# A change to a kernel

A Trainium2 kernel in raw Bass. Each change is traced through the code before it is run; then its result is given, and at the end why.

## The inputs

From the reference program:

~~~python
kernel_name = 'mk_gnn_resnorm_d4_gnn_r16_01fff4'
~~~

The reference program's inputs, by name, type and shape:

~~~text
x: float32 [6250, 128]
src: int32 [100000]
dst: int32 [100000]
edge_attr_3: float32 [100000, 3]
edge_weight: float32 [100000]
L0_gnn_W_att_w: float32 [128, 128]
L0_gnn_W_att_b: float32 [128]
L0_gnn_W1_w: float32 [128, 128]
L0_gnn_W1_b: float32 [128]
L0_gnn_W2_w: float32 [128, 128]
L0_gnn_W2_b: float32 [128]
L0_gnn_a: float32 [256, 1]
L1_gnn_Wq: float32 [128, 128]
L1_gnn_Wk: float32 [128, 128]
L1_gnn_Wv: float32 [128, 128]
L1_gnn_We: float32 [3, 4]
L1_gnn_Wo: float32 [128, 128]
L1_gnn_bo: float32 [128]
L1_gnn_Wm: float32 [256, 128]
L1_gnn_bm: float32 [128]
L2_gnn_We1: float32 [256, 64]
L2_gnn_be1: float32 [64]
L2_gnn_We2: float32 [64, 64]
L2_gnn_be2: float32 [64]
L2_gnn_Wn1: float32 [192, 128]
L2_gnn_bn1: float32 [128]
L2_gnn_Wn2: float32 [128, 128]
L2_gnn_bn2: float32 [128]
L3_gnn_W1: float32 [128, 128]
L3_gnn_b1: float32 [128]
L3_gnn_W2: float32 [128, 128]
L3_gnn_b2: float32 [128]
~~~

## The kernel

This version passes the check below. Parts that the changes do not touch are left out, as marked.

~~~python
import concourse.bass as bass
from concourse import mybir
from contextlib import ExitStack
F32 = mybir.dt.float32
BF16 = mybir.dt.bfloat16
I32 = mybir.dt.int32
U32 = mybir.dt.uint32
ALU = mybir.AluOpType
ACT = mybir.ActivationFunctionType
AX = mybir.AxisListType
P = 128
D = 128
N, E = 6250, 100000
ET = -(-E // P)
BT = 4
NT = -(-N // (P * BT)) * BT
NB = NT // BT
NP = NT * P
G = 4
RING = 4
USED = -(-N // P)
STEPS = -(-(ET + USED - 1) // (G * RING)) * G * RING
GROUPS = STEPS // G
ITERS = GROUPS // RING
SB = -(-STEPS // P)
COLS = SB * P
CG = 8
CRING = 12
CSLOTS = CG * CRING
CSTEP_GROUPS = STEPS // CG
# ... lines 31 to 36 stand in the diff
PAD_DST = 1 << 20
SORT = 8 * P
SORT_TILES = SORT
KEY_TOP = 1 << 30
KEY_BITS = 13
KEY_PAD = 511.75
SCALE = float(HD) ** -0.5
# ... lines 44 to 46 left out
    def __init__(self, eng, sem, base=0):
        self.eng, self.sem, self.base, self.n = eng, sem, base, 0
# ... lines 49 to 51 left out
    def wait(self):
        self.eng.wait_ge(self.sem, self.base + self.n)
# ... lines 54 to 63 left out
def build(nc, x, edge_i, edge_f, W_att_w, W_att_b, W1_w, W1_b, W2_w, W2_b, a_vec,
# ... lines 65 to 67 left out
    with ctx:
# ... lines 69 to 71 left out
        def sem(name, early_only=True):
            if early_only and early_sems is not None:
                early_sems.append(early.enter_context(nc.semaphore(name)))
                return early_sems[-1]
            return ctx.enter_context(nc.semaphore(name))
        def dram(name, shape):
            return nc.dram_tensor(name, shape, F32, kind="Internal").ap()
        t0 = dram("table_attention", [NP, 2 * D])
        t1 = dram("table_key_value", [NP, 2 * D])
        t2 = dram("table_edge_mlp", [NP, EH])
        rel2_dram = nc.dram_tensor("rel2_dram", [COLS * P], BF16, kind="Internal").ap()
        t3 = dram("table_gcn1", [NP, D])
        t4 = dram("table_gcn2", [NP, D])
        sorted_dram = dram("sorted_dram", [SORT_TILES, P])
        step2_slot_dram = nc.dram_tensor("step2_slot_dram", [COLS], I32, kind="Internal").ap()
        step2_node_dram = nc.dram_tensor("step2_node_dram", [COLS], I32, kind="Internal").ap()
        step_need_dram = nc.dram_tensor("step_need_dram", [COLS], I32, kind="Internal").ap()
        step2_need_dram = nc.dram_tensor("step2_need_dram", [COLS], I32, kind="Internal").ap()
        rel1_dram = nc.dram_tensor("rel1_dram", [COLS * P], BF16, kind="Internal").ap()
        step_slot_dram = nc.dram_tensor("step_slot_dram", [COLS], I32, kind="Internal").ap()
        step_node_dram = nc.dram_tensor("step_node_dram", [COLS], I32, kind="Internal").ap()
        xs = sb("x_nodes", [P, NT, D])
        acc_all = sb("acc", [P, NT + CG - BT, AW])
        acc = acc_all[:, 0:NT, :]
        tab = sb("tab", [P, NT, AW])
        arena = sb("arena", [P, NT * 3 * D // 2 + RING * G * 2 * D])
# ... lines 98 to 104 stand in the diff
        rel_rows = arena[:, LOOK2 + CSLOTS * EH:LOOK2 + CSLOTS * EH + 2 * CG * P].bitcast(BF16).rearrange("p (k e) -> p k e", k=2)
        src_t = sb("src_t", [P, COLS], I32)
        dst_score = look[:, :, :].rearrange("p t c -> p (t c)")
        dis = sb("dis", [P, NT])
        neg_max = sb("neg_max", [P, NT + G - 1])
        src_i = sb("src_i", [P, COLS], I32)
        rel = sb("rel", [P, COLS])
        ew = sb("ew", [P, COLS])
        key = sb("key", [P, SORT])
        step_node = sb("step_node", [1, COLS], I32)
        idx_now = sb("idx_now", [P, CSLOTS], I32)
        rel_now = sb("rel_now", [P, CSLOTS])
        ew_now = sb("ew_now", [P, RING * CG])
        bias_now = sb("bias_now", [P, RING, G * H])
        hot = sb("hot", [P, RING, G, P], BF16)
# ... lines 120 to 123 left out
        small = sb("small", [P, RING, 8 * G])
        junk = sb("junk", [P, 2, G * D])
        put_i = sb("put_i", [P, RING, G], I32)
        iota_i = sb("iota_i", [P, P], I32)
# ... lines 128 to 182 left out
        tabf = tab[:, :, :].rearrange("p t c -> p (t c)")
# ... lines 184 to 196 left out
        at = [0]
        def tab_rows(words, rows=P):
            at[0] += words
            return tabf[0:rows, at[0] - words:at[0]]
# ... lines 201 to 203 left out
        step2_slot, step2_offset, step2_node = (tab_rows(STEPS, 1).bitcast(I32) for _ in range(3))
        step2_need = tab_rows(CSTEP_GROUPS, 1).bitcast(I32)
        keep = NT * 3 * EH // 2
        assert at[0] <= keep
        rel2 = tabf[:, keep:keep + COLS]
        dst2_t = tabf[:, keep + COLS:keep + 2 * COLS].bitcast(I32)
        pair = [ctx.enter_context(nc.psum_tensor(f"pair{n}", [P, 1024], F32)) for n in range(4)]
        bank = [pair[n // 2][:, (n % 2) * 512:(n % 2 + 1) * 512] for n in range(8)]
        tile_rows = ringf[:, 0:2 * COLS].bitcast(I32).rearrange("p (b e r) -> p b e r", b=SB, e=2)
        tile_rows_f = ringf[:, 2 * COLS:3 * COLS]
        pad_key = tile_rows_f.rearrange("p (b r) -> p b r", b=SB)
        sort_a = hot[:, :, :, :].rearrange("p a b c -> p (a b c)").bitcast(F32)
# ... lines 216 to 219 left out
        pre_now = hot[:, :, :, :].rearrange("p a b c -> p (a b c)").bitcast(F32).rearrange("p (k u f) -> p k u f", k=2, u=CG)
        hotT8 = hotT[:, :, :].rearrange("p a b -> p (a b)").rearrange("p (k e) -> p k e", k=2)
        s2 = wide[:, :, :, :].rearrange("p a b c -> p (a b c)")[:, P:P + 2 * CG * EH].rearrange("p (k e) -> p k e", k=2)
        zeros2 = wide[0:1, :, :, :].rearrange("p a b c -> p (a b c)")[:, P + 2 * CG * EH:2 * P + 3 * CG * EH].bitcast(BF16)[:, 0:512]
        hot8 = hotf[:, :, :, :].rearrange("p a b c -> p (a b c)").rearrange("p (k u e) -> p k u e", k=2, u=CG)
        step_slot = hot[:, :, :, :].rearrange("p a b c -> p (a b c)").bitcast(I32)[0:1, 0:STEPS]
# ... lines 226 to 231 stand in the diff
        gathered = [sem(f"gathered{g}", False) for g in range(RING)]
        conv_gathered = [sem(f"conv_gathered{g}", False) for g in range(CRING)]
        conv_count = [0] * CRING
        slots_out = sem("slots_out", False)
# ... lines 236 to 240 left out
        node_out, steps_got, keys_done, tiles_done = sem("node_out"), sem("steps_got"), sem("keys_done"), sem("tiles_done")
# ... lines 242 to 247 left out
        tiles_kept = sem("tiles_kept")
# ... lines 249 to 253 left out
        rel1_b = junk[:, 1, :].bitcast(BF16)[:, 0:COLS].rearrange("p (b e) -> p b e", b=SB)
        NW = [0]
        EARLY = 4
        with nc.Block() as block:
            @block.sync
            def _(sp):
                with nc.allow_non_contiguous_dma(reason="last dst of each tile, columns of biases"):
                    sp.dma_start(last_i[:, :], edge_i[:, 2 * P - 1:2 * P].rearrange("t one -> one t")).then_inc(loaded_dst, 16)
# ... lines 262 to 264 left out
                    def row(dst, vec):
# ... lines 266 to 269 left out
                    for b in range(SB):
                        n = min(P, ET - b * P)
                        sp.dma_start(tile_rows[0:n, b, :, :].rearrange("p e r -> p (e r)"), edge_i[b * P:b * P + n, :]).then_inc(loaded_tiles, 16)
# ... lines 273 to 305 left out
                    sp.dma_start(step_node[:, :], step_node_dram.rearrange("(one s) -> one s", one=1)).then_inc(node_in, 16)
                    sp.wait_ge(slots_done, 1)
                    sp.dma_start(step_slot_dram.rearrange("(b p) -> p b", p=P), slot_i[:, :]).then_inc(slots_out, 16)
                    sp.dma_start(step_need_dram.rearrange("(b p) -> p b", p=P), need_i[:, :]).then_inc(slots_out, 16)
# ... lines 310 to 324 left out
            def _(pool):
                q_.iota(iota_i[:, :], pattern=[[1, P]], base=0, channel_multiplier=0).then_inc(iota_made, 1)
                q_.iota(part_i[:, :], pattern=[[P, SB]], base=0, channel_multiplier=1).then_inc(iota_made, 1)
                q_.iota(src_i[0:1, 0:ET], pattern=[[1, ET]], base=0, channel_multiplier=0).then_inc(iota_made, 1)
# ... lines 329 to 338 left out
                pool.wait_ge(keys_done, 1)
                for b in range(SB):
                    at = bass.IndirectOffsetOnAxis(ap=put_i[:, :, :].rearrange("p a b -> p (a b)")[:, b:b + 1].bitcast(U32), axis=0)
                    q_.indirect_dma_start(got_i[:, b, :], None, edge_i, at).then_inc(steps_got, 16)
# ... lines 343 to 348 left out
            def _(dve):
# ... lines 350 to 360 left out
                ch(v.tensor_copy(kv_row[:, :], src_i[0:1, 0:ET]))
                dve.wait_ge(loaded_dst, 16)
                ch(v.tensor_scalar(out=last_i[:, :], in0=last_i[:, :], scalar1=7, scalar2=None, op0=ALU.logical_shift_right))
                ch.wait()
                ch(v.tensor_copy(junk[0:1, :, :].rearrange("p a b -> p (a b)")[:, 0:ET], last_i[:, :]))
                ch(v.tensor_copy(iota_b[:, :], iota[:, :]))
                ch.wait()
                v.tensor_add(kv_row[:, :], kv_row[:, :], junk[0:1, :, :].rearrange("p a b -> p (a b)")[:, 0:ET]).then_inc(tile_row_done, 1)
# ... lines 369 to 372 left out
                ch(v.tensor_copy(keys[:, 512:ET], bank[1][:, 0:ET - 512]))
                ch.wait()
                for b in range(SB):
                    ch(v.scalar_tensor_tensor(out=tabf[:, b * ET:(b + 1) * ET], in0=keys[:, :], scalar=part[:, b:b + 1],
                                              in1=one_row[:, :], op0=ALU.is_lt, op1=ALU.mult,
                                              accum_out=small[:, 0, b:b + 1]))
                ch.wait()
                ch(v.tensor_scalar(out=small[:, 1, 0:SB], in0=small[:, 0, 0:SB], scalar1=float(ET - 1), scalar2=None, op0=ALU.min))
                ch.wait()
# ... lines 382 to 396 stand in the diff
                ch(v.memset(b0[:, D + 2:AW], 0.0))
                ch(v.memset(w0[:, D:AW], 0.0))
                ch.wait()
                dve.wait_ge(w_T, 1)
                ch(v.tensor_copy(w0[:, 0:D], bank[4][:, 0:D]))
# ... lines 402 to 407 left out
                dve.sem_inc(w0_made, 1)
                dve.wait_ge(loaded_tiles, 16 * SB)
                v.tensor_copy(tile_rows_f.rearrange("p (b r) -> p b r", b=SB), tile_rows[:, :, 0, :]).then_inc(tiles_ready, 1)
                ch.wait()
                ch(v.tensor_scalar(out=small[:, 0, 0:SB], in0=small[:, 2, 0:SB], scalar1=float(NT - 1), scalar2=None, op0=ALU.min))
                ch.wait()
# ... lines 414 to 421 stand in the diff
                ch(v.tensor_scalar(out=pad_key, in0=tile_rows[:, :, 1, :], scalar1=float(1 << KEY_BITS), scalar2=KEY_PAD, op0=ALU.is_ge, op1=ALU.mult))
                ch(v.tensor_copy(sign_i[:, :], part[:, 0:1]))
                ch(v.memset(key[:, COLS:SORT], KEY_PAD))
                ch(v.tensor_scalar(out=part1[:, :], in0=part[:, :], scalar1=1.0, scalar2=None, op0=ALU.add))
                ch.wait()
# ... lines 427 to 429 left out
                ch(v.tensor_tensor(out=key[:, 0:COLS], in0=key[:, 0:COLS], in1=tile_rows_f, op=ALU.max))
# ... lines 431 to 434 left out
                ch(v.tensor_scalar(out=sign[:, 0:1], in0=sign[:, 1:2], scalar1=-2.0, scalar2=1.0, op0=ALU.mult, op1=ALU.add))
# ... lines 436 to 491 left out
            def _(pe):
                pe.wait_ge(tile_row_done, 1)
                t_.matmul(bank[0][:, 0:512], ones[0:1, :], kv_row[:, 0:512], start=True, stop=True)
                t_.matmul(bank[1][:, 0:ET - 512], ones[0:1, :], kv_row[:, 512:ET], start=True, stop=True).then_inc(keys_T, 1)
# ... lines 496 to 536 left out
                pe.wait_ge(tiles_kept, 1)
# ... lines 538 to 547 left out
            def _(act):
                def turned(b):
                    act.wait_ge(x_T, b + 1)
                    if b >= 2:
                        act.wait_ge(score_mm, b - 1)
                    s_.copy(rT[:, b % 2, :], bank[4][:, :]).then_inc(xT_kept, 1)
                turned(0)
                for b in range(NB):
                    if b + 1 < NB:
                        turned(b + 1)
                    act.wait_ge(score_mm, b + 1)
                    s_.activation(dst_score[:, b * BT * P:(b + 1) * BT * P], bank[7][:, :], ACT.Identity, bias=wad[:, 1:2]).then_inc(score_kept, 1)
# ... lines 560 to 565 left out
        def place(k, g, placed, *columns):
            for now, every in columns + ((idx_now, src_i),):
                last = s_.copy(now[:, g * G:(g + 1) * G], every[:, bass.ds(k * G, G)])
            last.then_inc(placed, 1)
        def gather(pool, i, g, past, table, width, placed):
            k = i * RING + g
            pool.wait_ge(placed, k + 1)
# ... lines 573 to 575 left out
            pool.sem_inc(rounds, 1)
            for u in range(G):
                slot = g * G + u
                q_.indirect_dma_start(ring[:, slot, 0:width], None, table, bass.IndirectOffsetOnAxis(
                    ap=idx_now[:, slot:slot + 1].bitcast(U32), axis=0)).then_inc(gathered[g], 16)
# ... lines 581 to 597 left out
        def norm_stats(ch, y, var):
            ch.eng.sem_inc(rounds, 1)
# ... lines 600 to 602 left out
            ch.eng.sem_inc(rounds, 1)
# ... lines 604 to 620 left out
        l0_placed, l0_logit, l0_wide, l0_sum, l0_v, l0_p = (
            sem(f"l0_{n}") for n in ("placed", "logit", "wide", "sum", "vector", "prob"))
# ... lines 623 to 636 left out
        with nc.Block() as block:
            @block.vector
            def _(dve):
                regs = node_regs(dve, "l0_node", RING)
                now_at = [0]
                def sorting():
# ... lines 643 to 662 left out
                    def turn():
                        ch.wait()
                        turned.append((now_at[0], now, then))
                        dve.sem_inc(sort_rows, 1)
# ... lines 667 to 744 left out
                    v.tensor_tensor(out=then.rearrange("q (b p) -> q b p", **by_block), in0=last_i.rearrange("q (b p) -> q b p", **by_block),
                                    in1=iota[:, 1:1 + SORT // P].unsqueeze(2).to_broadcast([P, SORT // P, P]), op=ALU.add).then_inc(sort_last, 1)
# ... lines 747 to 763 left out
                    v.tensor_copy(put_i[:, :, :].rearrange("p a b -> p (a b)")[:, 0:SB], e).then_inc(sort_steps, 1)
# ... lines 765 to 800 left out
                    dve.sem_inc(sort_rel, 1)
# ... lines 802 to 808 left out
                def step(i, g, past, left):
                    k = i * RING + g
                    ch = Chain(dve, l0_v, 2 * k)
                    add = back(*later(i, g, -3)) if past >= 3 else lambda u: None
# ... lines 813 to 832 left out
                def back(i, g):
                    k = i * RING + g
                    nodes = nodes_of(dve, regs, g)
                    def add(u):
# ... lines 837 to 852 left out
                dve.sem_inc(l0_acc[G - 1], 2)
                load_nodes(dve, regs, 0, 0)
                unrolled(step_and_load)
                for g in range(RING - 3, RING):
                    add = back(ITERS - 1, g)
# ... lines 858 to 861 left out
            def _(pool):
                pool.wait_ge(t0_out[0], 16 * ((NB + 1) // 2))
                pool.wait_ge(t0_out[1], 16 * (NB // 2))
                for g in range(RING):
                    gather(pool, 0, g, g, t0, D + 2, l0_placed)
                with pool.Fori(1, ITERS - 3) as i:
                    for g in range(RING):
                        gather(pool, i, g, RING, t0, D + 2, l0_placed)
                pool.wait_ge(sort_steps, 1)
                pool.wait_ge(sort_written, 16)
                for b in range(SB):
                    at = bass.IndirectOffsetOnAxis(ap=put_i[:, :, :].rearrange("p a b -> p (a b)")[:, b:b + 1].bitcast(U32), axis=0)
                    q_.indirect_dma_start(key[:, b * P:(b + 1) * P], None, sorted_dram, at).then_inc(sort_got, 16)
                for k in range(LOOKED_UP, GROUPS):
                    gather(pool, k // RING, k % RING, RING, t0, D + 2, l0_placed)
            @block.sync
            def _(sp):
                sp.wait_ge(sort_rows, len(turned))
                sp.dma_start(sorted_dram.rearrange("(p t) e -> p (t e)", p=P), turned[-1][1]).then_inc(sort_written, 16)
                with nc.allow_non_contiguous_dma(reason="step tables"):
                    sp.wait_ge(sort_nodes, 1)
                    sp.dma_start(step2_node_dram.rearrange("(b p) -> p b", p=P), part_i[:, :]).then_inc(sort_out, 16)
                    sp.wait_ge(sort_slots, 1)
                    sp.dma_start(step2_slot_dram.rearrange("(b p) -> p b", p=P), slot_i[:, :]).then_inc(sort_out, 16)
                    sp.dma_start(step2_need_dram.rearrange("(b p) -> p b", p=P), need_i[:, :]).then_inc(sort_out, 16)
                sp.wait_ge(sort_rows_out, 1)
                sp.dma_start(rel2_dram.rearrange("(b p e) -> p b e", p=P, b=SB), rel_out.rearrange("p (b e) -> p b e", b=SB)).then_inc(sort_out, 16)
                sp.wait_ge(sort_out, 64)
            @block.scalar
            def _(act):
# ... lines 892 to 896 left out
                def step(i, g, past, left):
                    k = i * RING + g
                    act.wait_ge(l0_logit, k + 1)
                    s_.activation(small[:, g, 0:G], lg[:, g, 1, 0:G], ACT.Exp).then_inc(l0_p, 1)
# ... lines 901 to 915 left out
            def _(pe):
# ... lines 917 to 929 left out
                def step(i, g, past, left):
# ... lines 931 to 966 left out
        with nc.Block() as block:
            @block.vector
            def _(dve):
                ch = Chain(dve, n1_v)
                def front(b):
# ... lines 972 to 980 left out
                    v.tensor_tensor(out=n1C[b % 3], in0=n1A[b % 2], in1=xs[:, four(b), :], op=ALU.add).then_inc(n1_c, 1)
# ... lines 982 to 999 left out
                def mixed(b):
# ... lines 1001 to 1003 left out
                    v.tensor_tensor(out=flat(n1Y), in0=bank[1 + 5 * (b % 2)][:, :], in1=flat(n1C[b % 3]), op=ALU.add).then_inc(n1_mixed, 1)
# ... lines 1005 to 1127 left out
            def _(pool):
                pool.wait_ge(n1_hn, NB)
                q_.memset(acc_all[:, :, :], 0.0)
            @block.sync
            def _(sp):
                for b in range(NB):
                    sp.wait_ge(n1_kv_kept, b + 1)
                    sp.dma_start(t1.rearrange("(t p) c -> p t c", p=P)[:, four(b), :],
                                 n1KV[b % 2].rearrange("p (t c) -> p t c", t=BT)).then_inc(t1_out[b % 2], 16)
                sp.wait_ge(t1_out[0], 16 * ((NB + 1) // 2))
                sp.wait_ge(t1_out[1], 16 * (NB // 2))
# ... lines 1139 to 1145 left out
        with nc.Block() as block:
            @block.gpsimd
            def _(pool):
                pool.wait_ge(t1_out[0], 16 * ((NB + 1) // 2))
                pool.wait_ge(t1_out[1], 16 * (NB // 2))
                edge_rounds(pool, lambda i, g, past, left: gather(pool, i, g, past, t1, 2 * D, l1_placed))
            @block.sync
            def _(sp):
                def rows(k, n):
                    sp.dma_start(rel1_rows[:, n, :], rel1_dram[bass.ds(k * G * P, 2 * G * P)].partition_broadcast(P)).then_inc(l1_rel_in[n], 16)
                for n in range(2):
                    rows(2 * n, n)
                with sp.Fori(1, ITERS) as i:
                    for n in range(2):
                        sp.wait_ge(l1_hotT, i * RING + 2 * n - 2)
                        rows(i * RING + 2 * n, n)
            @block.scalar
            def _(act):
# ... lines 1164 to 1183 left out
                def weights(i, g):
# ... lines 1185 to 1187 left out
                    s_.activation(small[:, g, 2:3], small[:, (g - 1) % RING, 1:2], ACT.Exp, scale=-1.0,
                                  bias=small[:, g, 1:2]).then_inc(l1_p, 1)
                def step(i, g, past, left):
# ... lines 1191 to 1208 left out
            def _(pe):
# ... lines 1210 to 1218 left out
                def summed(i, g):
# ... lines 1220 to 1226 left out
                def step(i, g, past, left):
# ... lines 1228 to 1233 left out
                    t_.matmul(MB[:, 0:P], small[:, g, 0:1].to_broadcast([P, P]), ident[:, :], start=True, stop=True).then_inc(l1_gmB, 1)
# ... lines 1235 to 1239 left out
            def _(dve):
                regs = node_regs(dve, "l1_node")
                L1 = 5
                def add(i, g, u, nodes):
# ... lines 1244 to 1249 left out
                    else:
# ... lines 1251 to 1253 left out
                        v.scalar_tensor_tensor(out=here, in0=here, scalar=small[:, g, 2:3], in1=new,
                                               op0=ALU.mult, op1=ALU.add).then_inc(l1_acc[0], 1)
# ... lines 1256 to 1267 left out
                def step(i, g, past, left):
# ... lines 1269 to 1286 left out
                    v.reduce_max(small[:, g, 0:1], lg[:, g, 1, :], axis=AX.X).then_inc(l1_gm, 1)
# ... lines 1288 to 1303 left out
                dve.sem_inc(l1_acc[G - 1], 2)
                v.memset(small[:, RING - 1, 1:2], BIG).then_inc(l1_v, 1)
# ... lines 1306 to 1317 left out
            def _(sp):
                for used in early_sems[0::4]:
                    sp.sem_clear(used)
            @block.scalar
            def _(act):
                for used in early_sems[1::4]:
                    act.sem_clear(used)
            @block.vector
            def _(dve):
                for used in early_sems[2::4]:
                    dve.sem_clear(used)
            @block.tensor
            def _(pe):
                for used in early_sems[3::4]:
                    pe.sem_clear(used)
# ... lines 1333 to 1350 left out
        with nc.Block() as block:
            @block.vector
            def _(dve):
# ... lines 1354 to 1359 left out
                def mixed(b):
                    y = xs[:, four(b), :]
                    dve.wait_ge(n2_mm, b + 1)
                    v.tensor_tensor(out=n2A, in0=n2_mix[b % 2].rearrange("p (t d) -> p t d", t=BT),
                                    in1=bmb[:, :].unsqueeze(1).to_broadcast([P, BT, D]), op=ALU.add).then_inc(n2_mixed, 1)
# ... lines 1365 to 1369 left out
                def rest(b):
# ... lines 1371 to 1374 left out
                    v.tensor_tensor(out=n2T2[b % 2], in0=halves(b, 1), in1=be1b[:, :].unsqueeze(1).to_broadcast([P, BT, EH]),
                                    op=ALU.add).then_inc(n2_e_kept, 1)
# ... lines 1377 to 1493 left out
            def _(act):
# ... lines 1495 to 1525 left out
                s_.activation(rs[:, :, H], neg_max[:, 0:NT], ACT.Exp, scale=-1.0, bias=small[:, RING - 1, 1:2]).then_inc(n2_factor, 1)
# ... lines 1527 to 1546 left out
            def _(pool):
                pool.wait_ge(n2_agg, NB)
                q_.memset(acc_all[:, :, :], 0.0)
            @block.sync
            def _(sp):
                sp.dma_start(step2_node, step2_node_dram[0:STEPS].rearrange("(one s) -> one s", one=1)).then_inc(n2_rows, 16)
                sp.dma_start(step2_slot, step2_slot_dram[0:STEPS].rearrange("(one s) -> one s", one=1)).then_inc(n2_rows, 16)
                with nc.allow_non_contiguous_dma(reason="one entry per group of steps"):
                    sp.dma_start(step2_need, step2_need_dram[0:STEPS].rearrange("(one k u) -> one k u", one=1, u=CG)[:, :, CG - 1]).then_inc(n2_rows, 16)
                for b in range(NB):
                    sp.wait_ge(n2_e_kept, b + 1)
                    sp.dma_start(t2.rearrange("(t p) c -> p t c", p=P)[:, four(b), :], n2T2[b % 2]).then_inc(t2_out[b % 2], 16)
                sp.wait_ge(t2_out[0], 16 * ((NB + 1) // 2))
                sp.wait_ge(t2_out[1], 16 * (NB // 2))
                sp.wait_ge(n2_rows, 48)
        def conv_rounds(eng, body, groups):
            for g in range(CRING):
                body(0, g, g)
            with eng.Fori(1, groups // CRING) as i:
                for g in range(CRING):
                    body(i, g, i * CRING + g)
            for k in range(groups // CRING * CRING, groups):
                body(k // CRING, k % CRING, k)
        def count_landed(pool, k, tiles_landed):
            h = k % CRING
            pool.wait_ge(conv_gathered[h], conv_count[h] + 16 * CG * (k // CRING + 1))
            pool.sem_inc(tiles_landed, 1)
        def landed(pool, i, g, k, tiles_landed):
            if not isinstance(k, int) or k >= 2:
                h, j = (g - 2) % CRING, i - (1 if g < 2 else 0)
                pool.wait_ge(conv_gathered[h], conv_count[h] + 16 * CG * (j + 1))
                pool.sem_inc(tiles_landed, 1)
            else:
                pool.sem_inc(rounds, 1)
# ... lines 1581 to 1585 left out
        def at_least(eng, signal, k, more):
            if not isinstance(k, int) or k + more > 0:
                eng.wait_ge(signal, k + more)
        l2_landed, l2_clear = sem("l2_landed"), sem("l2_clear")
        (l2_placed, l2_hotT, l2_look, l2_pre, l2_s1, l2_s1T, l2_s1T_kept, l2_e, l2_s2, l2_same, l2_sum, l2_acc) = (
            sem(f"l2_{n}") for n in ("placed", "hotT", "look", "pre", "silu1", "silu1T", "silu1T_kept", "e", "silu2", "hot_sum", "sum", "acc"))
        l2_rel_in = [sem(f"l2_rel_in{n}") for n in range(2)]
        LB, ST, EB = bank[0:2], bank[2], bank[4]
        with nc.Block() as block:
# ... lines 1595 to 1597 left out
            def _(pool):
                def step(i, g, k):
                    pool.wait_ge(l2_placed, from_group(k, LAG))
                    landed(pool, i, g, k, l2_landed)
                    for u in range(CG):
                        slot = g * CG + u
                        if isinstance(k, int) and k == CTILE_GROUPS - 1 and u == CG // 2:
                            count_landed(pool, k - 1, l2_landed)
                        q_.indirect_dma_start(mlp_ring[:, slot * EH:(slot + 1) * EH], None, t2, bass.IndirectOffsetOnAxis(
                            ap=idx_now[:, slot:slot + 1].bitcast(U32), axis=0)).then_inc(conv_gathered[g], 16)
                pool.wait_ge(t2_out[0], 16 * ((NB + 1) // 2))
                pool.wait_ge(t2_out[1], 16 * (NB // 2))
                conv_rounds(pool, step, CTILE_GROUPS)
                count_landed(pool, CTILE_GROUPS - 1, l2_landed)
            @block.sync
            def _(sp):
                def rows(k, n):
                    sp.dma_start(rel_rows[:, n, :], rel2_dram[bass.ds(k * CG * P, 2 * CG * P)].partition_broadcast(P)).then_inc(l2_rel_in[n], 16)
                for n in range(2):
                    rows(2 * n, n)
                with sp.Fori(1, CSTEP_GROUPS // 4) as i:
                    for n in range(2):
                        sp.wait_ge(l2_hotT, i * 4 + 2 * n - 2)
                        rows(i * 4 + 2 * n, n)
            @block.scalar
            def _(act):
                def place_tiles(k, g):
                    return s_.copy(idx_now[:, g * CG:(g + 1) * CG], dst2_t[:, bass.ds(k * CG, CG)])
# ... lines 1626 to 1635 left out
                def step(i, g, k):
# ... lines 1637 to 1644 left out
                    if not isinstance(k, int) or k + LAG + 1 < CSTEP_GROUPS:
                        at_least(act, l2_same, k, LAG + 2 - CRING)
                        place_steps(k + LAG + 1, (g + LAG + 1) % CRING).then_inc(l2_placed, 1)
# ... lines 1648 to 1655 left out
            def _(pe):
# ... lines 1657 to 1667 left out
                def turn(k, g):
                    pe.wait_ge(l2_s1, k + 1)
                    at_least(pe, l2_s1T_kept, k, 0)
                    pe.sem_inc(rounds, 1)
# ... lines 1672 to 1683 left out
                def summed(k, g):
# ... lines 1685 to 1695 left out
                def step(i, g, k):
# ... lines 1697 to 1709 left out
            def _(dve):
                first = [dve.alloc_register(f"l2_node{g}") for g in range(2)]
                slots = [dve.alloc_register(f"l2_slot{u}") for u in range(CG)]
                need = [dve.alloc_register(f"l2_need{n}") for n in range(2)]
                def hot_look(i, g, k):
                    dve.wait_ge(l2_rel_in[g % 4 // 2], 16 * (k // 4 + 1) if isinstance(k, int) else 4 * k - 4 * (g % 4) + 16)
# ... lines 1716 to 1718 left out
                def before_silu(i, g, k):
# ... lines 1720 to 1723 left out
                    for u in range(CG):
                        slot = dve.snap(slots[u], min_val=0, max_val=CSLOTS - 1)
                        last = v.tensor_add(pre_now[:, g % 2, u, :], LB[g % 2][:, u * EH:(u + 1) * EH], mlp_ring[:, bass.ds(slot * EH, EH)])
                    last.then_inc(l2_pre, 1)
                def hot_sum(k, g):
                    dve.wait_ge(l2_placed, from_group(k, LAG))
# ... lines 1730 to 1732 left out
                def add(k, g):
# ... lines 1734 to 1742 left out
                def step(i, g, k):
# ... lines 1744 to 1757 left out
                add(CSTEP_GROUPS - 1, CSTEP_GROUPS - 1)
        for k in range(CTILE_GROUPS):
            conv_count[k % CRING] += 16 * CG
        (n3_xT, n3_sumT, n3_xT_kept, n3_sumT_kept, n3_h_mm, n3_h_kept, n3_mm, n3_mixed, n3_stats, n3_std, n3_factors, n3_xn, n3_xnT,
         n3_xnT_kept, n3_t_mm, n3_t_kept, t3_out, n3_v, n3_slots) = (
            sem(f"n3_{n}") for n in (
             "xT", "sumT", "xT_kept", "sumT_kept", "h_mm", "h_kept", "mm", "mixed", "stats", "std", "factors", "xn", "xnT",
             "xnT_kept", "t_mm", "t_kept", "t3_out", "vector", "slots"))
        CHUNKS = [(0, 5), (5, 10), (10, NB)]
        HIDDEN, ROOT, TABLE = range(3)
        ORDER = ([(HIDDEN, b) for b in range(6)] + [(ROOT, 0)]
                 + [step for b in range(5) for step in ((TABLE, b), (HIDDEN, 6 + b))] + [(ROOT, 1)]
                 + [step for b in range(2) for step in ((TABLE, 5 + b), (HIDDEN, 11 + b))]
                 + [(TABLE, 7), (TABLE, 8), (ROOT, 2)] + [(TABLE, b) for b in range(9, NB)])
        assert sorted(b for kind, b in ORDER if kind == HIDDEN) == list(range(NB)) == sorted(b for kind, b in ORDER if kind == TABLE)
# ... lines 1773 to 1775 left out
        with nc.Block() as block:
            @block.sync
            def _(sp):
                for b in range(NB):
                    sp.wait_ge(n3_t_kept, b + 1)
                    sp.dma_start(t3.rearrange("(t p) c -> p t c", p=P)[:, four(b), :], acc[:, four(b), 0:D]).then_inc(t3_out, 16)
                sp.wait_ge(slots_out, 32)
# ... lines 1783 to 1790 stand in the diff
                def mixed(b):
                    y = xs[:, four(b), :]
                    dve.wait_ge(n3_mm, b + 1)
                    v.tensor_tensor(out=n3A[b % 2].rearrange("p (t d) -> p t d", t=BT), in0=mix_bank[b % 2].rearrange("p (t d) -> p t d", t=BT),
                                    in1=bn2b[:, :].unsqueeze(1).to_broadcast([P, BT, D]), op=ALU.add).then_inc(n3_mixed, 1)
                    dve.wait_ge(n3_mixed, b + 1)
                    ch(v.scalar_tensor_tensor(out=y, in0=y, scalar=2.0, in1=n3A[b % 2].rearrange("p (t d) -> p t d", t=BT),
                                              op0=ALU.mult, op1=ALU.add))
# ... lines 1799 to 1812 left out
                def table_rows(b):
                    dve.wait_ge(n3_t_mm, b + 1)
                    v.tensor_tensor(out=acc[:, four(b), 0:D], in0=bank[5][:, :].rearrange("p (t d) -> p t d", t=BT),
# ... lines 1816 to 1829 left out
            def _(pe):
# ... lines 1831 to 1863 left out
                def table(b):
# ... lines 1865 to 1887 left out
            def _(act):
# ... lines 1889 to 1914 left out
                for kind, b in ORDER:
# ... lines 1916 to 1928 left out
                            ready += 1
                    else:
                        normal_turned(b)
                        if ready < known:
                            normalized(ready, [c for c in range(3) if ready < CHUNKS[c][1]][0])
# ... lines 1934 to 1956 stand in the diff
                        return s_.copy(idx_now[:, g * CG:(g + 1) * CG], src_t[:, bass.ds(k * CG, CG)])
                    def place_steps(k, g):
                        at = slice(g % RING * CG, (g % RING + 1) * CG)
                        s_.copy(rel_now[:, at], rel[:, bass.ds(k * CG, CG)])
# ... lines 1961 to 1970 stand in the diff
                    last.then_inc(placed, 1)
                    if also_act:
                        also_act()
                    conv_rounds(act, step, CSTEP_GROUPS - RING)
                @block.tensor
                def _(pe):
                    slots = [pe.alloc_register(f"{name}_slot{u}") for u in range(CG)]
                    offsets = [pe.alloc_register(f"{name}_offset{u}") for u in range(CG)]
                    need = [pe.alloc_register(f"{name}_need{n}") for n in range(2)]
                    def step(i, g, k):
                        window = pair[g % 3]
                        pe.reg_load(slots, step_slot[0:1, bass.ds(k * CG, CG)])
                        pe.reg_load(offsets, step_offset[0:1, bass.ds(k * CG, CG)])
                        pe.wait_ge(cleared, k + 1)
                        for h in range(2):
                            t_.matmul(window[:, h * 512:h * 512 + D], zeros[:, 0:P], zeros[:, 0:D], start=True, stop=False)
# ... lines 1987 to 1993 stand in the diff
                        for h in range(2):
                            last = t_.matmul(window[:, h * 512:h * 512 + 2], zeros[:, 0:P], zeros[:, 0:2], start=False, stop=True)
                        last.then_inc(summed, 1)
                    conv_rounds(pe, step, CSTEP_GROUPS)
                @block.vector
                def _(dve):
                    first = [dve.alloc_register(f"{name}_node{g}") for g in range(2)]
                    def front(k, g):
                        dve.wait_ge(placed, 1 + (max(0, k - RING + 1) if isinstance(k, int) else k - RING + 1))
                        at_least(dve, summed, k, -1)
# ... lines 2004 to 2007 left out
                        last.then_inc(hot_made, 1)
                    def back(k, g):
                        dve.reg_load([first[g % 2]], step_node[0:1, bass.ds(k * CG, 1)])
                        node = dve.snap(first[g % 2], min_val=0, max_val=NT - BT)
                        dve.wait_ge(summed, k + 1)
                        at_least(dve, added, k, 0)
                        here = acc_all[:, bass.ds(node, CG), 0:D]
                        v.tensor_add(here, here, pair[g % 3][:, :].rearrange("p (t d) -> p t d", t=CG)).then_inc(added, 1)
                        if not isinstance(k, int) or k + 3 < CSTEP_GROUPS:
                            dve.wait_ge(added, k + 1)
                            v.memset(pair[g % 3][:, :], 0.0).then_inc(cleared, 1)
                    def both(i, g, k):
                        if not isinstance(k, int) or k + 2 < CSTEP_GROUPS:
                            front(k + 2, g + 2)
                        back(k, g)
                    for n in range(3):
                        v.memset(pair[n][:, :], 0.0).then_inc(cleared, 1)
                    for k in range(2):
                        front(k, k)
# ... lines 2027 to 2033 stand in the diff
        def keep_last_bias():
            s_.copy(last_bias, bg2[:, :].unsqueeze(1).to_broadcast([P, BT, D])).then_inc(bias_kept, 1)
        def add_last_bias():
            v.wait_ge(bias_kept, 1)
            for b in range(NB):
                v.tensor_tensor(out=xs[:, four(b), :], in0=xs[:, four(b), :], in1=last_bias, op=ALU.add)
        convolution("c1", t3, t3_out, keep_last_bias, add_last_bias)
        n4_r, n4_rT, n4_rT_kept, n4_mm, n4_kept, t4_out = (
            sem(f"n4_{n}") for n in ("sum", "sumT", "reluT_kept", "mm", "kept", "t4_out"))
        n4R = [part8[n] for n in range(4)]
        turn_bank, out_bank = [bank[0], bank[1]], [bank[2], bank[3]]
        with nc.Block() as block:
            @block.vector
            def _(dve):
                def spread(b):
                    return dis[:, four(b)].unsqueeze(2).to_broadcast([P, BT, D])
                def front(b):
                    if b >= 4:
                        dve.wait_ge(n4_rT, b - 3)
                    v.tensor_tensor(out=n4R[b % 4], in0=acc[:, four(b), 0:D], in1=spread(b), op=ALU.mult).then_inc(n4_r, 1)
                for b in range(3):
                    front(b)
                for b in range(NB):
                    if b + 3 < NB:
                        front(b + 3)
                    dve.wait_ge(n4_mm, b + 1)
                    v.tensor_tensor(out=acc[:, four(b), 0:D], in0=out_bank[b % 2].rearrange("p (t d) -> p t d", t=BT),
                                    in1=spread(b), op=ALU.mult).then_inc(n4_kept, 1)
            @block.tensor
            def _(pe):
                def turn(b):
                    pe.wait_ge(n4_r, b + 1)
                    if b >= 2:
                        pe.wait_ge(n4_rT_kept, b - 1)
                    for u in range(BT):
                        last = t_.transpose(turn_bank[b % 2][:, u * P:(u + 1) * P], n4R[b % 4][:, u, :], ident[:, :])
                    last.then_inc(n4_rT, 1)
                turn(0)
                turn(1)
                for b in range(NB):
                    pe.wait_ge(n4_rT_kept, b + 1)
                    if b >= 2:
                        pe.wait_ge(n4_kept, b - 1)
                    for u in range(BT):
                        at = slice(u * P, (u + 1) * P)
                        last = t_.matmul(out_bank[b % 2][:, at], rT[:, b % 2, at], wg2[:, :], start=True, stop=True)
                    last.then_inc(n4_mm, 1)
                    if b + 2 < NB:
                        turn(b + 2)
            @block.scalar
            def _(act):
                for b in range(NB):
                    act.wait_ge(n4_rT, b + 1)
                    if b >= 2:
                        act.wait_ge(n4_mm, b - 1)
                    s_.activation(rT[:, b % 2, :], turn_bank[b % 2], ACT.Relu, bias=bg1c[:, 0:1]).then_inc(n4_rT_kept, 1)
            @block.sync
            def _(sp):
                for b in range(NB):
                    sp.wait_ge(n4_kept, b + 1)
                    sp.dma_start(t4.rearrange("(t p) c -> p t c", p=P)[:, four(b), :], acc[:, four(b), 0:D]).then_inc(t4_out, 16)
                sp.wait_ge(t4_out, 16 * NB)
# ... lines 2096 to 2127 left out
            def _(act):
                def std(b):
                    act.wait_ge(n5_var, b + 1)
                    s_.activation(n5F[b % 2][:, :, 0], n5M[b % 2][:, :, 1], ACT.Sqrt, bias=eps[:, 0:1]).then_inc(n5_std, 1)
                std(0)
                for b in range(NB):
                    if b:
                        act.wait_ge(n5_done, b)
                    if b + 1 < NB:
                        std(b + 1)
                    act.wait_ge(n5_factors, b + 1)
                    for u in range(BT):
                        t = b * BT + u
                        last = s_.activation(xs[:, t, :], xs[:, t, :], ACT.Identity, scale=n5F[b % 2][:, u, 0:1], bias=n5F[b % 2][:, u, 1:2])
                    last.then_inc(n5_done, 1)
            @block.sync
            def _(sp):
                for b in range(NB):
                    sp.wait_ge(n5_done, b + 1)
                    sp.dma_start(out.rearrange("(t p) c -> p t c", p=P)[:, four(b), :], xs[:, four(b), :]).then_inc(n5_out, 16)
                sp.wait_ge(n5_out, 16 * NB)
# ... lines 2149 to 2163 left out
              "edge_i": _np.concatenate([tiled(a["src"], 0), tiled(a["dst"], PAD_DST)], axis=1),
# ... lines 2165 to 2173 left out
~~~

## The check

Each version is built for the chip and then run in the instruction-level simulator with its race detector on. The run must end, and the outputs must be finite and agree with the reference within bounds. A version can fail by a data race, a semaphore race, a deadlock, NaN or inf, wrong values, a read of memory that it has not written, or a refusal by the build. The simulator fills memory that was never written with NaN and refuses most reads of bytes that still belong to an earlier tile. The race detector takes semaphore waits and drains, with what follows from them, as order. Queue order serves between TensorE's matmuls and transposes, except in the row-tile case below; on another engine it does not order a compute instruction's write after an earlier compute instruction's read, whatever the distance. It also counts as data races, when nothing orders them, two engines on one PSUM bank and 32-partition quadrant, reads included; two matmuls from different row tiles of one tiling mode into one bank and quadrant; and two Pool instructions in which different Q7 cores both read or both write the same 16 partitions, the cores being counted from each operand's start partition. A wait on an engine's compute instruction covers its earlier compute instructions. Most reads of SBUF or PSUM bytes last written under another tensor's name are refused, padding included.

## Change 1, to the kernel above

~~~diff
--- before.py
+++ after.py
@@ -31,6 +31,12 @@
 CTILE_GROUPS = -(-ET // CG)
 CROUNDS = CSTEP_GROUPS // CRING
 LAG = -(-(CSLOTS - CG - USED) // CG)
+SPAN = CSLOTS + 1
+LONE = ET // SPAN
+RTILE_GROUPS = -(-(ET - LONE) // CG)
+RLAG = (CSLOTS - CG - USED - LONE + 2) // CG
+assert LONE == CSTEP_GROUPS // CRING == RTILE_GROUPS // CRING and RTILE_GROUPS % CRING == 1
+assert CG * (RTILE_GROUPS - 1) + LONE <= ET
 AW = 132
 H, HD = 4, 32
 EH = 64
@@ -98,7 +104,7 @@
         look = arena[:, 0:NT * D].rearrange("p (t c) -> p t c", t=NT)
         hotT_f = arena[:, NT * D:NT * D + RING * G * P].rearrange("p (a e) -> p a e", a=RING)
         ring = arena[:, NT * 3 * D // 2:NT * 3 * D // 2 + RING * G * 2 * D].rearrange("p (s d) -> p s d", s=RING * G)
-        conv_ring = arena[:, 0:CSLOTS * D]
+        conv_ring = arena[:, 0:(CSLOTS + LONE) * D]
         LOOK2 = NT * 3 * EH // 2
         look2 = arena[:, 0:LOOK2].bitcast(BF16).rearrange("p (t c) -> p t c", t=NT)
         mlp_ring = arena[:, LOOK2:LOOK2 + CSLOTS * EH]
@@ -226,6 +232,7 @@
         step_offset = hotT[:, :, :].rearrange("p a b -> p (a b)").bitcast(I32)[0:1, 0:STEPS]
         zeros = wide[0:1, 0, :, :].rearrange("p u c -> p (u c)").bitcast(BF16)[:, 0:512]
         step_need = hot[:, :, :, :].rearrange("p a b c -> p (a b c)").bitcast(I32)[0:1, STEPS:STEPS + CSTEP_GROUPS]
+        lone_src = tabf[0:1, 0:LONE * P].bitcast(I32)
         slot_i = sb("slot_i", [P, SB], I32)
         need_i = sb("need_i", [P, SB], I32)
         rounds = sem("gather_rounds", False)
@@ -382,15 +389,26 @@
                 v.tensor_copy(put_i[:, :, :].rearrange("p a b -> p (a b)")[:, 0:SB], small[:, 1, 0:SB]).then_inc(keys_done, 1)
                 ch(v.tensor_sub(small[:, 2, 0:SB], part[:, :], small[:, 1, 0:SB]))
                 slot = small[:, 2, SB:2 * SB]
+                dense, spans, passed = small[:, 1, SB:2 * SB], small[:, 0, SB:2 * SB], small[:, 3, SB:2 * SB]
                 ch(v.tensor_copy(slot, small[:, 1, 0:SB]))
-                for m in (8 * CSLOTS, 4 * CSLOTS, 2 * CSLOTS, CSLOTS):
-                    ch.wait()
-                    ch(v.tensor_scalar(out=small[:, 3, SB:2 * SB], in0=slot, scalar1=float(m), scalar2=float(-m), op0=ALU.is_ge, op1=ALU.mult))
-                    ch.wait()
-                    ch(v.tensor_add(slot, slot, small[:, 3, SB:2 * SB]))
-                dve.wait_ge(keys_done, 1)
-                ch(v.tensor_scalar(out=need_i[:, :], in0=put_i[:, :, :].rearrange("p a b -> p (a b)")[:, 0:SB], scalar1=3, scalar2=None,
-                                   op0=ALU.logical_shift_right))
+                ch(v.memset(spans, 0.0))
+                for m in (8, 4, 2, 1):
+                    ch.wait()
+                    ch(v.tensor_scalar(out=passed, in0=slot, scalar1=float(m * SPAN), scalar2=float(m), op0=ALU.is_ge, op1=ALU.mult))
+                    ch.wait()
+                    ch(v.tensor_add(spans, spans, passed))
+                    ch(v.scalar_tensor_tensor(out=slot, in0=passed, scalar=-float(SPAN), in1=slot, op0=ALU.mult, op1=ALU.add))
+                ch.wait()
+                ch(v.tensor_sub(dense, small[:, 1, 0:SB], spans))
+                ch(v.tensor_scalar(out=passed, in0=slot, scalar1=float(CSLOTS), scalar2=None, op0=ALU.is_ge))
+                ch.wait()
+                ch(v.tensor_sub(dense, dense, passed))
+                ch(v.tensor_mul(spans, spans, passed))
+                ch.wait()
+                ch(v.tensor_copy(need_i[:, :], dense))
+                ch(v.tensor_add(slot, slot, spans))
+                ch.wait()
+                ch(v.tensor_scalar(out=need_i[:, :], in0=need_i[:, :], scalar1=3, scalar2=None, op0=ALU.logical_shift_right))
                 ch.wait()
                 v.tensor_copy(slot_i[:, :], slot).then_inc(slots_done, 1)
                 ch(v.memset(b0[:, D:D + 1], 1.0))
@@ -414,8 +432,19 @@
                 v.tensor_copy(part_i[:, :], small[:, 0, 0:SB]).then_inc(tiles_done, 1)
                 ch(v.tensor_scalar(out=small[:, 3, 0:SB], in0=small[:, 2, 0:SB], scalar1=float(P), scalar2=None, op0=ALU.mult))
                 dve.wait_ge(tiles_T, 1)
-                ch(v.tensor_copy(src_t[:, 0:512], bank[6][:, :]))
-                v.tensor_copy(src_t[:, 512:COLS], bank[7][:, 0:COLS - 512]).then_inc(tiles_kept, 1)
+                whole = 512 // SPAN
+                part_in, part_out = 512 - whole * SPAN, whole * CSLOTS
+                rest, after = CSLOTS - part_in, (whole + 1) * SPAN - 512
+                ch(v.tensor_copy(src_t[:, 0:part_out].rearrange("p (n r) -> p n r", r=CSLOTS),
+                                 bank[6][:, 0:whole * SPAN].rearrange("p (n r) -> p n r", r=SPAN)[:, :, 0:CSLOTS]))
+                ch(v.tensor_copy(src_t[:, part_out:part_out + part_in], bank[6][:, whole * SPAN:512]))
+                ch(v.tensor_copy(src_t[:, part_out + part_in:part_out + CSLOTS], bank[7][:, 0:rest]))
+                more = LONE - whole - 1
+                ch(v.tensor_copy(src_t[:, part_out + CSLOTS:LONE * CSLOTS].rearrange("p (n r) -> p n r", r=CSLOTS),
+                                 bank[7][:, after:after + more * SPAN].rearrange("p (n r) -> p n r", r=SPAN)[:, :, 0:CSLOTS]))
+                left = RTILE_GROUPS * CG - LONE * CSLOTS
+                v.tensor_copy(src_t[:, LONE * CSLOTS:LONE * CSLOTS + left],
+                              bank[7][:, after + more * SPAN:after + more * SPAN + left]).then_inc(tiles_kept, 1)
                 keys_i = key[:, 0:COLS].bitcast(I32).rearrange("p (b r) -> p b r", b=SB)
                 ch(v.tensor_scalar(out=keys_i, in0=tile_rows[:, :, 0, :], scalar1=KEY_BITS, scalar2=KEY_TOP,
                                    op0=ALU.logical_shift_left, op1=ALU.bitwise_or))
@@ -1783,8 +1812,10 @@
                 sp.dma_start(step_slot, step_slot_dram[0:STEPS].rearrange("(one s) -> one s", one=1)).then_inc(n3_slots, 16)
                 with nc.allow_non_contiguous_dma(reason="one entry per group of steps"):
                     sp.dma_start(step_need, step_need_dram[0:STEPS].rearrange("(one k u) -> one k u", one=1, u=CG)[:, :, CG - 1]).then_inc(n3_slots, 16)
+                sp.dma_start(lone_src.rearrange("one (n e) -> one n e", e=P),
+                             edge_i[0:LONE * SPAN, :].rearrange("(one n r) c -> one n r c", one=1, r=SPAN)[:, :, CSLOTS, 0:P]).then_inc(n3_slots, 16)
                 sp.wait_ge(t3_out, 16 * NB)
-                sp.wait_ge(n3_slots, 32)
+                sp.wait_ge(n3_slots, 48)
             @block.vector
             def _(dve):
                 ch = Chain(dve, n3_v)
@@ -1934,23 +1965,38 @@
                             ready += 1
                 assert ready == NB
         def convolution(name, table, table_out, also_act=None, also_dve=None):
-            placed, tiles_landed, hot_made, summed, added, cleared = (
-                sem(f"{name}_{n}") for n in ("placed", "landed", "hot", "sum", "acc", "cleared"))
+            placed, tiles_landed, hot_made, summed, added, cleared, row_in, lone_landed = (
+                sem(f"{name}_{n}") for n in ("placed", "landed", "hot", "sum", "acc", "cleared", "row_in", "lone_landed"))
             with nc.Block() as block:
                 @block.gpsimd
                 def _(pool):
                     def step(i, g, k):
-                        pool.wait_ge(placed, 1 + (max(0, k - LAG) if isinstance(k, int) else k - LAG))
+                        pool.wait_ge(placed, 1 + (max(0, k - RLAG) if isinstance(k, int) else k - RLAG))
+                        if g == 1 and not isinstance(k, int):
+                            pool.wait_ge(lone_landed, i)
                         landed(pool, i, g, k, tiles_landed)
                         for u in range(CG):
                             slot = g * CG + u
-                            if isinstance(k, int) and k == CTILE_GROUPS - 1 and u == CG // 2:
+                            if isinstance(k, int) and k == RTILE_GROUPS - 1 and u == CG // 2:
+                                pool.wait_ge(lone_landed, LONE)
                                 count_landed(pool, k - 1, tiles_landed)
                             q_.indirect_dma_start(conv_ring[:, slot * D:(slot + 1) * D], None, table, bass.IndirectOffsetOnAxis(
                                 ap=idx_now[:, slot:slot + 1].bitcast(U32), axis=0)).then_inc(conv_gathered[g], 16)
                     pool.wait_ge(table_out, 16 * NB)
-                    conv_rounds(pool, step, CTILE_GROUPS)
-                    count_landed(pool, CTILE_GROUPS - 1, tiles_landed)
+                    conv_rounds(pool, step, RTILE_GROUPS)
+                    count_landed(pool, RTILE_GROUPS - 1, tiles_landed)
+                @block.sync
+                def _(sp):
+                    at = [sp.alloc_register(f"{name}_row{u}") for u in range(CG)]
+                    sp.wait_ge(table_out, 16 * NB)
+                    for n in range(LONE):
+                        for p in range(P):
+                            if p % CG == 0:
+                                sp.reg_load(at, lone_src[0:1, n * P + p:n * P + p + CG])
+                            row = sp.snap(at[p % CG], min_val=0, max_val=NP - 1)
+                            sp.dma_start(conv_ring[p:p + 1, (CSLOTS + n) * D:(CSLOTS + n + 1) * D], table[bass.ds(row, 1), :]).then_inc(row_in, 16)
+                        sp.wait_ge(row_in, 16 * P * (n + 1))
+                        sp.sem_inc(lone_landed, 1)
                 @block.scalar
                 def _(act):
                     def place_tiles(k, g):
@@ -1961,10 +2007,10 @@
                         return s_.copy(ew_now[:, at], ew[:, bass.ds(k * CG, CG)])
                     def step(i, g, k):
                         act.wait_ge(summed, k + 1)
-                        if not isinstance(k, int) or k + LAG + 1 < CTILE_GROUPS:
-                            place_tiles(k + LAG + 1, (g + LAG + 1) % CRING)
+                        if not isinstance(k, int) or k + RLAG + 1 < RTILE_GROUPS:
+                            place_tiles(k + RLAG + 1, (g + RLAG + 1) % CRING)
                         place_steps(k + RING, g + RING).then_inc(placed, 1)
-                    for k in range(LAG + 1):
+                    for k in range(RLAG + 1):
                         place_tiles(k, k)
                     for k in range(RING):
                         last = place_steps(k, k)
@@ -1987,7 +2033,7 @@
                         pe.wait_ge(hot_made, k + 1)
                         pe.wait_ge(tiles_landed, rows_of(pe, need, step_need, k))
                         for u in range(CG):
-                            slot = pe.snap(slots[u], min_val=0, max_val=CSLOTS - 1)
+                            slot = pe.snap(slots[u], min_val=0, max_val=CSLOTS + LONE - 1)
                             offset = pe.snap(offsets[u], min_val=0, max_val=CG - 1)
                             t_.matmul(window[:, bass.ds(offset * D, D)], hot8[:, g % 2, u, :], conv_ring[:, bass.ds(slot * D, D)],
                                       start=False, stop=False)
@@ -2027,7 +2073,7 @@
                     if also_dve:
                         also_dve()
                     conv_rounds(dve, both, CSTEP_GROUPS)
-            for k in range(CTILE_GROUPS):
+            for k in range(RTILE_GROUPS):
                 conv_count[k % CRING] += 16 * CG
         last_bias = pair[3][:, 0:BT * D].rearrange("p (t d) -> p t d", t=BT)
         bias_kept = sem("bias_kept")
~~~

### Trace

1. The hunks in order.
- Constants: `SPAN`, `LONE`, `RTILE_GROUPS`, `RLAG`, two asserts.
- `conv_ring` grows by `LONE` slots in `arena`.
- New name `lone_src` on partition 0 of `tabf`.
- VectorE computes `slot_i` and `need_i` modulo `SPAN` in `small`; the `keys_done` wait goes.
- `src_t` is filled from `bank[6]` and `bank[7]` by five copies that skip the lone tiles.
- SP loads `lone_src` from `edge_i`; the `n3_slots` wait becomes 48.
- `convolution`: semaphores `row_in` and `lone_landed`, Pool waits, a new SP block of row DMAs.
- ScalarE uses `RLAG` and `RTILE_GROUPS` for `place_tiles`.
- The TensorE `slot` bound rises to `CSLOTS + LONE - 1`.
- `conv_count` advances over `RTILE_GROUPS`.

2. Constants. ET = 782, NT = 52, USED = 49, STEPS = 832, SB = 7, COLS = 896, CSLOTS = 96, CSTEP_GROUPS = 104, LAG = 5. SPAN = 97, LONE = 8, RTILE_GROUPS = ceil(774/8) = 97, RLAG = 33 // 8 = 4. The first assert reads 8 == 104 // 12 == 97 // 12 and 97 % 12 == 1; the second reads 776 <= 782. Both hold.

3. Space. `arena` has 9984 + 4096 = 14080 words and `conv_ring` needs 104 × 128 = 13312, so it fits with no new allocation. `lone_src` takes words 0 to 1023 of `tabf`. Other users of those words, and of `arena` words 12288 to 13311, would be defined in lines left out.

4. Slot arithmetic. Tile t = 96 gives spans 0, slot 96, passed 1, dense 95, final slot 96, need 11. Tile 97 gives spans 1, slot 0, dense 96, need 12. Tile 775 gives spans 7, slot 96 + 7 = 103, dense 767, need 95. Tile 781 gives spans 8, slot 5, dense 773, need 96. Slot 103 equals the new `max_val`. Is any rewrite of `passed`, `slot` or `need_i` unordered? Each follows a `ch.wait()`, and `spans` is memset before the first wait of the loop. The removed `keys_done` wait guarded a VectorE read of `put_i`, and that read is removed with it.

5. The `src_t` copies. whole = 5, part_in = 27, part_out = 480, rest = 69, after = 70, more = 2, left = 776 − 768 = 8.
- `src_t[0:480]` comes from `bank[6][0:485]`.
- `[480:507]` comes from `bank[6][485:512]`.
- `[507:576]` comes from `bank[7][0:69]`, so tile 581 is skipped.
- `[576:768]` comes from `bank[7][70:264]`.
- `[768:776]` comes from `bank[7][264:272]`, tiles 776 to 783.
The outputs are disjoint and `tiles_kept` rides on the last copy, which covers the earlier four. The written range ends at column 775, where the removed lines wrote all 896.

6. `lone_src`. The DMA reads rows 96 + 97n, columns `0:P`, the source half of `edge_i`. Three DMAs share `n3_slots` and SP waits for the full 48, ahead of its own `reg_load` in the later block.

7. SP row DMAs. After `sp.wait_ge(table_out, 16 * NB)` come 128 DMAs per lone tile, each into partition p of slot 96 + n. The wait is 2048, 4096, up to 16384. Could a later tile's increments fill an earlier wait, the trap that the Trainium skill, DMA: Bandwidth & Descriptors, describes for DMAs in flight on one semaphore? Tile n + 1 is issued only after `sp.wait_ge(row_in, 16 * P * (n + 1))`, so each value is the full count. The page DMA: Bandwidth & Descriptors does not say how high a semaphore may count.

8. Do TensorE reads of a lone slot follow the landing? Lone tile n has need 12n + 11. `landed` counts that group at Pool step 12n + 13, which is i = n + 1, g = 1, just after `pool.wait_ge(lone_landed, i)`. The loop covers i = 1 to 7, tiles 0 to 6. Group 95 is counted at k = 96, u = 4, behind `pool.wait_ge(lone_landed, LONE)`. The body of `rows_of` is left out. On the printed lines the chain from SP through Pool to `tiles_landed` is whole.

9. Ring reuse. Pool group k waits `placed` ≥ k − 3. `placed` reaches j + 2 after `summed` ≥ j + 1, so steps up to 8k − 33 are done. The overwritten group k − 12 has dense ≤ 8k − 89; its last step is at most dense + spans + 48 = 8k − 41 + spans. With spans ≤ 8 this is inside the bound. ScalarE step j places group j + 5 and raises `placed` to j + 2, exactly what Pool group j + 5 needs. It overwrites the indices of group j − 7. Step 8j + 7 uses a tile ≥ 8j − 41, dense ≥ 8j − 50, so its need is at least j − 7 and those gathers have been counted.

10. Deadlock? TensorE group k needs a tile group ≤ k, counted at Pool step k + 2, which asks `summed` ≥ k − 2. SP depends on `table_out` alone. At k = 96 Pool counts groups 94, 95 and 96, 97 counts in all, and `conv_count` follows the same 97 groups. No cycle forms.

11. The ScalarE loop against step 5. `conv_rounds(act, step, CSTEP_GROUPS - RING)` has 100 groups: k = 0 to 11 static, `Fori(1, 8)` for k = 12 to 95, then 96 to 99 static. The guard is `if not isinstance(k, int) or k + RLAG + 1 < RTILE_GROUPS`, so inside the `Fori` it never cuts `place_tiles`, which reads `src_t[:, bass.ds(k * CG, CG)]`.
- k = 12 places group 17, columns 136 to 143.
- k = 91 places group 96, columns 768 to 775, the last written.
- k = 92 places group 97, columns 776 to 783.
- k = 95 places group 100, columns 800 to 807.
The old loop overran too, to group 101 and column 815, but `src_t[:, 512:COLS]` had written those columns. `src_t` is its own tensor, `sb("src_t", [P, COLS], I32)`, and no printed line now writes columns 776 to 895. Pool gathers stop at group 96, so the copied words are never used as indices, yet the read itself takes place on every schedule.

12. Weighing. The asserts, slot arithmetic, semaphore counts and lags close. The read in step 11 is certain on the printed lines and falls at i = 7, g = 8 of `c1`. Possible but not shown are an overlap of `lone_src` with another user of `tab`, which would come earlier, and a build limit on semaphores or SP registers. The forecast is a failure by a ScalarE read of `src_t` columns 776 to 783, which were never written.

Verdict before the run: it reads memory that it has not written, or goes out of bounds (chance of passing: 27 in 100).

### Result

The version read memory that it had not written, or went out of bounds.

~~~text
RuntimeError: Attempt to read data for sbuf tensor src_t (id: 10) accessed memory that's uninitialized
~~~

## Trying a fix

Step 11 found it: the message's `src_t` is the tensor whose columns from 776 on lost their writer, while `place_tiles` reads to 807. The last copy must reach 808; `bank[7]` holds 120 columns from 264 to 383, so `left` can carry it to 887.

~~~diff
--- before.py
+++ after.py
@@ -443,5 +443,5 @@
                 ch(v.tensor_copy(src_t[:, part_out + CSLOTS:LONE * CSLOTS].rearrange("p (n r) -> p n r", r=CSLOTS),
                                  bank[7][:, after:after + more * SPAN].rearrange("p (n r) -> p n r", r=SPAN)[:, :, 0:CSLOTS]))
-                left = RTILE_GROUPS * CG - LONE * CSLOTS
+                left = COLS - 512 - after - more * SPAN
                 v.tensor_copy(src_t[:, LONE * CSLOTS:LONE * CSLOTS + left],
                               bank[7][:, after + more * SPAN:after + more * SPAN + left]).then_inc(tiles_kept, 1)
~~~

`left` becomes 896 - 512 - 70 - 194 = 120, so the copy ends at `src_t` column 887 and reads only the `bank[7]` columns that the original copy read. Both convolutions then place groups up to 100 from written words, and Pool still stops at group 96. No semaphore count changes. The open risk is a hidden fault in the later SP rows: `lone_src` may share `tab` words with a user in left-out lines. A pass is more likely than not. Chance of passing: 66 in 100.

The patched version passed the check.

The run confirms that writing columns 776 to 887 ends the refusal; the patched version was not run on a chip. The patch only quiets the check: `place_tiles` still copies unused groups 97 to 100. It gives up no overlap and no part of the change. "The last copy must reach 808" is too strong: another write could fill columns 776 to 807, and leaving out the `place_tiles` of groups 97 to 100 in the ScalarE `Fori`, while its trips still run `place_steps`, would mend it at the reader. That "both convolutions" do so rests on left-out lines for the second.

## Why change 1 failed

The message's rule decides the case: a ScalarE copy's read of never-written SBUF bytes is refused, whether or not the value is used. The guard's `not isinstance(k, int)` makes the read certain inside `Fori`. Before the change, the copy into `src_t[:, 512:COLS]` protected the overrun.

By the printed code only the checker objects (chip not run): the surplus groups land in `idx_now` groups 1 to 4, whose earlier groups 85 to 88 have been gathered by then (step 9). Pool's later groups 89 to 96 use groups 5 to 11 and 0, and `place_tiles(k, k)` refills them before the next convolution gathers.

The trace in hindsight. Steps 5 and 11 decided it and hold.

Step 10 says "SP depends on `table_out` alone"; SP also waits on `row_in`, raised by its own DMAs, which adds no cycle.

Step 3 is wrong to put the other users of those words in left-out lines: `ring` (`arena` words 9984 to 14079), `rel_rows` (words 11136 to 13183) and the write to `tabf[:, b * ET:(b + 1) * ET]` are printed, and their printed uses stand in earlier blocks. Step 8 (`rows_of`) rested on left-out lines. The run showed no second fault. The patched version keeps `lone_src`, both new semaphores, the SP registers and the 16384 wait, so the doubts of step 12 about an overlap or a build limit close for the build and the simulator.

To carry over. When a change shortens the range that fills a table, compute the highest index read inside each `Fori` body, because a guard of the form `not isinstance(k, int) or ...` cuts only the static trips. Compare that index with the last column written.
